# A change to a kernel

A Trainium2 kernel in raw Bass. Each change is traced through the code before it is run; then its result is given, and at the end why.

## The inputs

From the reference program:

~~~python
kernel_name = 'mk_cond_resid_d4_seqx_r8_0f8b9c'
~~~

The reference program's inputs, by name, type and shape:

~~~text
x: float32 [8, 128, 512]
itok_B_0_23: int32 [8]
itok_B_0_15: int32 [8]
itok_B_3_7: int32 [8]
itok_Bx16_0_63: int32 [8, 16]
itok_B_207_1644: int32 [8]
L0_cond_W: float32 [512, 512]
L0_cond_b: float32 [512]
L0_cond_lora_As: float32 [32, 512, 16]
L0_cond_lora_Bs: float32 [32, 16, 512]
L1_cond_weight: float32 [16, 512, 512]
L2_cond_A: float32 [8, 512, 16]
L2_cond_B: float32 [8, 16, 512]
L3_cond_Wq: float32 [4096, 512]
L3_cond_Wk: float32 [1024, 512]
L3_cond_Wv: float32 [1024, 512]
L3_cond_Wo: float32 [512, 4096]
L3_cond_q_norm_w: float32 [128]
L3_cond_k_norm_w: float32 [128]
L3_cond_k_cache: float32 [64, 32, 8, 128]
L3_cond_v_cache: float32 [64, 32, 8, 128]
~~~

## The kernel

This version passes the check below. Parts that the changes do not touch are left out, as marked.

~~~python
from contextlib import ExitStack
import numpy as np
import concourse.bass as bass
from concourse import mybir
ALU = mybir.AluOpType
ACT = mybir.ActivationFunctionType
F32 = mybir.dt.float32
F32R = mybir.dt.float32r
I32 = mybir.dt.int32
P = 128
B = 8
HID = 512
# ... lines 13 to 15 left out
HQ, HK, D = 32, 8, 128
GROUP = HQ // HK
PAGES, PSIZE, NPP = 64, 32, 16
CACHE = NPP * PSIZE
CCH = CACHE // P
CH = CCH + 1
KEYS = CACHE + P
ROWS_PER_PAGE = PSIZE // CCH
UNITS = HK * B
# ... lines 25 to 33 stand in the diff
LORA_SCALE = 2.0
NEG = -1e30
# ... lines 36 to 41 left out
def build(nc, x, x_t, ids0, ids1, ids2, table, lens, w0_t, bias0, lora_a, lora_b, w1_t, w2_b, w2_a,
          w_qkvo, q_norm, k_norm, k_rows, v_rows, inv_freq, row_in_table, ident_in, out):
    ctx = ExitStack()
    with ctx:
        def sem(name):
            return ctx.enter_context(nc.semaphore(name))
        def sb(name, shape, dt=F32, scope=ctx):
            return scope.enter_context(nc.sbuf_tensor(name, shape, dt))
        def pb(name, shape, scope=ctx):
# ... lines 51 to 60 left out
        pos = sb("pos", [P, CACHE])
        len_f = sb("len_f", [P, B])
        row_id = sb("row_id", [P, UNITS], I32)
        neg_half = sb("neg_half", [P, GROUP + 1])
        x_s = sb("x_s", [P, 2, HID], F32R)
        k_raw = sb("k_raw", [P, CCH * D])
# ... lines 67 to 73 stand in the diff
        w_rounded = sem("w_rounded")
        x_s_in, k_in, v_in = sem("x_s_in"), sem("k_in"), sem("v_in")
# ... lines 76 to 81 left out
        def weight_high(copy, chunk, raw):
            return copy(w_hi_flat[:, bass.ds(w_home(chunk), WCH)], raw)
        def weight_low(chunk, raw):
            hi = w_hi_flat[:, bass.ds(w_home(chunk), WCH)]
            lo = w_lo_flat[:, bass.ds(w_home(chunk), WCH)]
            return nc.gpsimd.tensor_tensor(lo, raw, hi.bitcast(F32), ALU.subtract)
        with ExitStack() as p1:
# ... lines 89 to 137 left out
            def psem(name):
                return ctx.enter_context(nc.semaphore(name))
            w0_in = [psem(f"w0_in_{k}") for k in range(KT)]
            ids_in, other_ids_in, bias_in, ident_in_place = (psem(s) for s in ("ids_in", "other_ids_in", "bias_in", "ident_in_place"))
            x_in, xt_in, ab0_in, w1_in, ab2_in = (
                [psem(f"{name}_{which}") for which in ("even", "odd")] for name in ("x_in", "xt_in", "ab0_in", "w1_in", "ab2_in"))
            ones_set = psem("ones_set")
            w0_hi_out, w0_lo_out = psem("w0_hi_out"), psem("w0_lo_out")
            xt_hi_out, xt_lo_out = psem("xt_hi_out"), psem("xt_lo_out")
            base_done, h0_done, h0_out, l0_done, x1_out = (psem(s) for s in ("base_done", "h0_done", "h0_out", "l0_done", "x1_out"))
            t1_done, t1_out, l1_done, x2_out = (psem(s) for s in ("t1_done", "t1_out", "l1_done", "x2_out"))
            t2_done, t2_out, h2_done, h2_out = (psem(s) for s in ("t2_done", "t2_out", "h2_done", "h2_out"))
            l2_done, x3_out, y_out, t3_done = (psem(s) for s in ("l2_done", "x3_out", "y_out", "t3_done"))
            t3_hi, t3_lo, xt_stored = (psem(s) for s in ("t3_hi", "t3_lo", "xt_stored"))
            tab8_set, pool_step, arg_set, trig_done, tables_set = (
                psem(s) for s in ("tab8_set", "pool_step", "arg_set", "trig_done", "tables_set"))
            w_first_in = [psem(f"w_first_in_{which}") for which in ("even", "odd")]
            def one(t, at):
                return t[bass.ds(at, 1)].rearrange("a p k r -> p (a k) r") if len(t.shape) == 4 else t[bass.ds(at, 1)].rearrange("a p c -> (a p) c")
        with ExitStack() as p2:
            mask = sb("mask", [P, KEYS], scope=p2)
            rot_a = sb("rot_a", [P, GROUP + 1, D], scope=p2)
            rot_b = sb("rot_b", [P, GROUP + 1, D], scope=p2)
            rot = sb("rot", [P, GROUP + 1, D], scope=p2)
            key_sum = sb("key_sum", [P, D], scope=p2)
            junk = sb("junk", [P, GROUP + 1, D], scope=p2)
            sq = sb("sq", [P, GROUP + 1], scope=p2)
# ... lines 165 to 184 stand in the diff
            ps_q = pb("ps_q", [P, 512], p2)
            ps_kv = pb("ps_kv", [P, 512], p2)
            ps_o1 = pb("ps_o1", [P, 512], p2)
            ps_o = (ps_o0, ps_o1)
            def psem(name):
                return ctx.enter_context(nc.semaphore(name))
            mask_set = psem("mask_set")
            q_proj, kv_proj = psem("q_proj"), psem("kv_proj")
            sq_done, var_done, rstd_done, gain_done = (psem(s) for s in ("sq_done", "var_done", "rstd_done", "gain_done"))
            key_rotated = psem("key_rotated")
            q_rotated, q_summed, key_summed, key_scaled, rot_turned = (
                psem(s) for s in ("q_rotated", "q_summed", "key_summed", "key_scaled", "rot_turned"))
            qt_hi_out, qt_lo_out = psem("qt_hi_out"), psem("qt_lo_out")
# ... lines 198 to 204 stand in the diff
            MIDDLE = KEYS - (512 - P)
            CUTS = ((KEYS - MIDDLE, KEYS), (0, KEYS - MIDDLE)), ((0, MIDDLE), (MIDDLE, KEYS))
# ... lines 207 to 222 stand in the diff
                @block.sync
                def _(sp):
                    def first_input(i, s, first=False):
                        e, at = 2 * i + s, slot(s)
                        if not first:
                            sp.wait_ge(l0_done, e - 1)
                            sp.nop(nofuse=True)
# ... lines 230 to 282 left out
                    def next_input(u):
                        sp.wait_ge(kv_proj, u)
                        sp.nop(nofuse=True)
                        sp.dma_start(x_s[:, :, :].bitcast(F32), xt_dram[bass.ds(u & 7, 1), :, :, :].rearrange("a p s c -> p (a s) c")).then_inc(x_s_in, 16)
                    def next_weights(n):
# ... lines 288 to 307 stand in the diff
                    def store_out(u):
                        sp.wait_ge(y_added, u + 1)
# ... lines 310 to 321 stand in the diff
                    next_input(1)
                    next_weights(0)
                    sp.wait_ge(xt_stored, 16 * B)
                    step(0, True, True, False, first=True)
                    with sp.Fori(1, UNITS - AHEAD - 1) as n:
# ... lines 327 to 336 stand in the diff
                @block.gpsimd
                def _(pool):
                    steps = [0]
                    def step(ins):
                        steps[0] += 1
                        ins.then_inc(pool_step, 1)
                        pool.wait_ge(pool_step, steps[0])
# ... lines 344 to 375 left out
                    for row, row_set, raw, rows, arrived in ((k_row, k_row_set, k_raw, k_rows, k_in), (v_row, v_row_set, v_raw, v_rows, v_in)):
                        nc.gpsimd.tensor_copy(row[:, :], row_id[:, 0:1]).then_inc(row_set, 1)
                        pool.wait_ge(row_set, 1)
                        nc.gpsimd.indirect_dma_start(
                            raw[:, :], None, rows, bass.IndirectOffsetOnAxis(row[:, 0:1], axis=0)).then_inc(arrived, 16)
                    def load_chunk(j, at):
                        pool.dma_start(w_raw[:, at, :], one(w_qkvo, 2 * j + at)).then_inc(w_first_in[at], 16)
                    def split_chunk(j, at):
                        c = 2 * j + at
                        pool.wait_ge(w_first_in[at], 16 * (j + 1))
                        pool.nop(nofuse=True)
                        weight_high(nc.gpsimd.tensor_copy, c, w_raw[:, at, :]).then_inc(w_rounded, 1)
                        pool.wait_ge(w_rounded, c + 1)
# ... lines 389 to 405 stand in the diff
                        nc.gpsimd.tensor_copy(row[:, :], row_id[:, bass.ds(u, 1)]).then_inc(row_set, 1)
                        pool.wait_ge(row_set, u + 1)
                        pool.nop(nofuse=True)
                        nc.gpsimd.indirect_dma_start(
                            raw[:, :], None, rows, bass.IndirectOffsetOnAxis(row[:, 0:1], axis=0)).then_inc(arrived, 16)
                    def next_keys(u):
                        pool.wait_ge(kc_turned, u)
                        gather(u, k_row, k_row_set, k_raw, k_rows, k_in)
# ... lines 414 to 423 stand in the diff
                        nc.gpsimd.tensor_tensor(rstd[:, :], var[:, :], neg_half[:, :], ALU.pow).then_inc(rstd_done, 1)
                    def move_new_value(u, values):
                        pool.wait_ge(vn_out, u + 1)
                        if values:
# ... lines 428 to 434 stand in the diff
                                next_values(n - 1)
# ... lines 436 to 457 stand in the diff
                def _(act):
                    def copy(dst, src):
                        return nc.scalar.activation(dst, src, ACT.Copy)
                    act.dma_start(ids[:, 0, :], ids0).then_inc(ids_in, 16)
                    def input_high(i, s, first=False):
# ... lines 463 to 465 left out
                        copy(xbt_hi[:, :], xbt[:, slot(s), :]).then_inc(xt_hi_out, 1)
# ... lines 467 to 471 left out
                    def first_turned(e, first=False):
# ... lines 473 to 475 left out
                        copy(x1t[:, :], ps_t1[:, :]).then_inc(t1_out, 1)
                    def second_turned(e, first=False):
# ... lines 478 to 480 left out
                        copy(x2t[:, :], ps_t2[:, :]).then_inc(t2_out, 1)
                    def second_low_rank(e, first=False):
# ... lines 483 to 485 left out
                        copy(h2[:, :], ps_h2[0:RANK, 0:P]).then_inc(h2_out, 1)
                    def third_turned(e, first=False):
# ... lines 488 to 490 left out
                        copy(x3t[:, 0, :], ps_t3[:, :]).then_inc(t3_hi, 1)
# ... lines 492 to 511 left out
                    for k in range(KT):
                        act.wait_ge(w0_in[k], 16)
                        copy(w0_hi[:, k, :], w0_raw[:, k, :]).then_inc(w0_hi_out, 1)
# ... lines 515 to 527 left out
                    def copy(dst, src):
                        return nc.scalar.activation(dst, src, ACT.Copy)
                    def square(src, h):
                        nc.scalar.activation(junk[:, h, :], src, ACT.Square, accum_out=sq[:, h:h + 1]).then_inc(sq_done, 1)
                    def query_squares(u, heads, first=False):
                        act.wait_ge(q_rotated, u + 1)
                        if not first:
                            act.wait_ge(var_done, u)
                        for h in heads:
                            square(ps_q[:, h * D:(h + 1) * D], h)
                    def key_squares(u):
                        act.wait_ge(kv_proj, u + 1)
                        square(ps_kv[:, 0:D], GROUP)
                    def scale_key(u):
                        act.wait_ge(key_summed, u + 1)
                        act.wait_ge(rstd_done, u + 1)
                        nc.scalar.activation(rot[:, GROUP, :], key_sum[:, :], ACT.Copy, scale=rstd[:, GROUP:GROUP + 1]).then_inc(key_scaled, 1)
                    def cached_high(u, first=False):
                        act.wait_ge(kc_turned, u + 1)
# ... lines 547 to 556 stand in the diff
                            act.wait_ge(out_proj, u)
# ... lines 558 to 564 stand in the diff
                        nc.scalar.activation(prob[:, h, :], prob[:, h, :], ACT.Exp, bias=low[:, h:h + 1], scale=-1.0,
                                             accum_out=total[:, h:h + 1]).then_inc(exp_done, 1)
# ... lines 567 to 579 stand in the diff
                            place_rest(n - 1, first=not head)
                        exps(n, 0)
# ... lines 582 to 600 stand in the diff
                    second_turned(B - 1)
                    query_squares(0, range(GROUP), first=True)
                    key_squares(0)
                    new_value(0, first=True)
# ... lines 605 to 621 stand in the diff
                def _(pe):
# ... lines 623 to 706 left out
                    def weight_rows(unit, at, size):
                        home = ((unit >> 3) & 1) * WCOLS + at
                        return w_hi_flat[:, bass.ds(home, size)], w_lo_flat[:, bass.ds(home, size)]
                    def project(dst, u, at, size, products=range(3 * KT)):
                        for i in products:
                            k = i // 3
                            w, w_rest = weight_rows(u, k * WQKV + at, size)
# ... lines 714 to 728 stand in the diff
                        for c in range(CCH):
                            mm = nc.tensor.transpose(ps_x[:, c * P:(c + 1) * P], k_raw[:, c * D:(c + 1) * D], ident[:, :])
                        mm.then_inc(kc_turned, 1)
                    def turn_rotated(u):
                        pe.wait_ge(q_summed, u + 1)
                        pe.wait_ge(key_scaled, u + 1)
                        for h in range(GROUP):
                            nc.tensor.transpose(ps_q[:, h * P:(h + 1) * P], rot[:, h, :], ident[:, :])
                        nc.tensor.transpose(ps_kv[:, 2 * D:3 * D], rot[:, GROUP, :], ident[:, :]).then_inc(rot_turned, 1)
                    def score_pair(n, pair):
                        pe.wait_ge(low_done, GROUP * n + 2 * pair)
                        heads = 2 * pair, 2 * pair + 1
                        def part(h, piece):
                            lo, hi = CUTS[h % 2][piece]
                            q = qt_hi[:, h * P:(h + 1) * P], qt_lo[:, h * P:(h + 1) * P]
                            return three(ps_s[:, score_slot(h) + lo:score_slot(h) + hi], q,
                                         (keys_of(kt_hi, n, lo, hi), keys_of(kt_lo, n, lo, hi)), True, True)
                        for h in heads:
                            part(h, 0)
                        for h in heads:
                            part(h, 1).then_inc(scores, 1)
                    def values(u, first=False):
                        pe.wait_ge(v_in, 16 * (u + 1))
                        pe.wait_ge(vn_moved, u + 1)
                        pe.wait_ge(pt_in, 16 * NB * (u + 1))
                        if not first:
                            pe.wait_ge(ot_lo_out, 2 * u)
                        for pair in (0, 1):
                            if pair == 1 and not first:
                                pe.wait_ge(y_added, u)
                            for c in range(CH):
                                v = v_raw[:, c * D:(c + 1) * D] if c < CCH else v_new[:, :]
                                mm = nc.tensor.matmul(ps_o[pair][:, 0:PAIR], v, turned_probs(c, pair),
                                                      start=c == 0, stop=c == CH - 1)
                            mm.then_inc(pv_done, 1)
                    def put_out(u):
                        pe.wait_ge(ot_lo_out, 2 * u + 2)
                        for h in range(GROUP):
# ... lines 767 to 786 stand in the diff
                    project_queries(0, first=True)
                    project_new_key(0, first=True)
# ... lines 789 to 793 left out
                    turn_rotated(0)
                    pe.wait_ge(x3_out, B)
                    pe.wait_ge(t3_lo, B - 1)
# ... lines 797 to 805 stand in the diff
                @block.vector
                def _(dve):
                    def rest(dst, src, high):
                        return nc.vector.tensor_tensor(dst, src, high.bitcast(F32), ALU.subtract)
                    def input_low(i, s):
                        dve.wait_ge(xt_hi_out, 2 * i + s + 1)
                        rest(xbt_lo[:, :], xbt[:, slot(s), :], xbt_hi[:, :]).then_inc(xt_lo_out, 1)
                    def third_turned(e):
                        dve.wait_ge(t3_hi, e + 1)
                        rest(x3t[:, 1, :], ps_t3[:, :], x3t[:, 0, :]).then_inc(t3_lo, 1)
# ... lines 816 to 827 left out
                    def keep_sum(e):
                        dve.wait_ge(x3_out, e + 1)
                        nc.vector.tensor_copy(y[:, bass.ds(e, 1), :].rearrange("p a c -> p (a c)"), x3[:, :]).then_inc(y_out, 1)
# ... lines 831 to 856 left out
                    for k in range(KT):
                        dve.wait_ge(w0_hi_out, k + 1)
                        rest(w0_lo[:, k, :], w0_raw[:, k, :], w0_hi[:, k, :]).then_inc(w0_lo_out, 1)
# ... lines 860 to 876 left out
                    def rest(dst, src, high):
                        return nc.vector.tensor_tensor(dst, src, high.bitcast(F32), ALU.subtract)
# ... lines 879 to 886 left out
                    def rotate_queries(u, first=False):
                        dve.wait_ge(q_proj, u + 1)
                        if not first:
                            dve.wait_ge(q_summed, u)
                        q = ps_q[:, :].rearrange("p (h d) -> p h d", h=GROUP)
                        nc.vector.tensor_tensor(rot_a[:, 0:GROUP, :], q, cos_q[:, bass.ds(u & 7, 1), :].broadcast_to([P, GROUP, D]), ALU.mult)
                    def rotate_queries_rest(u):
                        q = ps_q[:, :].rearrange("p (h d) -> p h d", h=GROUP)
                        for here, there, sines in halves(u, sin_q, GROUP):
                            ins = nc.vector.tensor_tensor(rot_b[:, 0:GROUP, here], q[:, :, there], sines, ALU.mult)
                        ins.then_inc(q_rotated, 1)
                    def variances(u, first=False):
                        dve.wait_ge(sq_done, (GROUP + 1) * (u + 1))
                        dve.wait_ge(vn_out, u + 1)
                        if not first:
                            dve.wait_ge(rstd_done, u)
                        nc.vector.tensor_scalar(var[:, :], sq[:, :], 1.0 / D, EPS, ALU.mult, ALU.add).then_inc(var_done, 1)
                    def rotate_key(u, first=False):
                        if not first:
                            dve.wait_ge(key_scaled, u)
                        key = ps_kv[:, 0:D].rearrange("p (h d) -> p h d", h=1)
                        nc.vector.tensor_tensor(rot_a[:, GROUP:, :], key, cos_k[:, bass.ds(u & 7, 1), :], ALU.mult)
                        for here, there, sines in halves(u, sin_k, 1):
                            ins = nc.vector.tensor_tensor(rot_b[:, GROUP:, here], key[:, :, there], sines, ALU.mult)
                        ins.then_inc(key_rotated, 1)
                        dve.wait_ge(key_rotated, u + 1)
                        nc.vector.tensor_tensor(key_sum[:, :], rot_a[:, GROUP, :], rot_b[:, GROUP, :], ALU.add).then_inc(key_summed, 1)
                    def gains(u, first=False):
                        dve.wait_ge(rstd_done, u + 1)
                        nc.vector.tensor_scalar(q_gain[:, :], rstd[:, 0:GROUP], -SCALE, None, ALU.mult).then_inc(gain_done, 1)
                    def weights_high(n):
                        dve.wait_ge(w_raw_in, 16 * (n + 1))
                        weight_high(nc.vector.tensor_copy, n + AHEAD, w_raw[:, 0, :]).then_inc(w_rounded, 1)
                    def cached_low(u):
                        dve.wait_ge(kc_hi_out, u + 1)
# ... lines 922 to 927 stand in the diff
                        dve.wait_ge(ot_hi_out, 2 * u + pair + 1)
                        half = slice(pair * PAIR, (pair + 1) * PAIR)
                        rest(ot_lo[:, half], ps_o[pair][:, 0:PAIR], ot_hi[:, half]).then_inc(ot_lo_out, 1)
                    def lowest(n, h):
                        dve.wait_ge(scores, GROUP * n + h + 1)
                        dve.nop(nofuse=True)
                        nc.vector.tensor_tensor_reduce(
                            out=prob[:, h, :], in0=ps_s[:, score_slot(h):score_slot(h) + KEYS], in1=mask[:, :], scale=q_gain[:, h:h + 1], scalar=3.0e38,
                            op0=ALU.add, op1=ALU.min, accum_out=low[:, h:h + 1]).then_inc(low_done, 1)
                    def inverse(n, h):
                        dve.wait_ge(exp_done, GROUP * n + h + 1)
                        nc.vector.reciprocal(inv[:, h:h + 1], total[:, h:h + 1]).then_inc(inv_done, 1)
                    def add_out(u):
                        dve.wait_ge(out_proj, u + 1)
                        yb = y[:, bass.ds(u & 7, 1), :].rearrange("p a c -> p (a c)")
                        nc.vector.tensor_tensor(yb, ps_o1[:, :], yb, ALU.add).then_inc(y_added, 1)
                    def turn_blocks(n, h, first=False):
# ... lines 945 to 958 stand in the diff
                        if weights:
# ... lines 960 to 985 stand in the diff
                            dve.wait_ge(low_done, GROUP * (n + 1))
                            set_mask(n + 1)
                    dve.wait_ge(tables_set, 1)
                    rotate_queries(0, first=True)
                    rotate_queries_rest(0)
                    rotary_tables(wk_row, wk_signed, cos_k, sin_k)
                    variances(0, first=True)
                    dve.wait_ge(tables_set, 2)
                    rotate_key(0, first=True)
                    dve.wait_ge(x2_out, B)
# ... lines 996 to 1014 stand in the diff
                    out_low(UNITS - 1, 1)
                    add_out(UNITS - 1)
# ... lines 1017 to 1074 left out
~~~

## The check

Each version is built for the chip and then run in the instruction-level simulator with its race detector on. The run must end, and the outputs must be finite and agree with the reference within bounds. A version can fail by a data race, a semaphore race, a deadlock, NaN or inf, wrong values, a read of memory that it has not written, or a refusal by the build. The simulator fills memory that was never written with NaN and refuses most reads of bytes that still belong to an earlier tile. The race detector takes semaphore waits and drains, with what follows from them, as order. Queue order serves between TensorE's matmuls and transposes, except in the row-tile case below; on another engine it does not order a compute instruction's write after an earlier compute instruction's read, whatever the distance. It also counts as data races, when nothing orders them, two engines on one PSUM bank and 32-partition quadrant, reads included; two matmuls from different row tiles of one tiling mode into one bank and quadrant; and two Pool instructions in which different Q7 cores both read or both write the same 16 partitions, the cores being counted from each operand's start partition. A wait on an engine's compute instruction covers its earlier compute instructions. Most reads of SBUF or PSUM bytes last written under another tensor's name are refused, padding included.

## Change 1, to the kernel above

~~~diff
--- before.py
+++ after.py
@@ -25,9 +25,11 @@
 WQKV = GROUP * D + 2 * D
 WCOLS = KT * WQKV + GROUP * HID
 WCH = WCOLS // B
-AHEAD = B + 1
+AHEAD = B + 2
 BLOCK = 32
 NB = P // BLOCK
+PLANES = GROUP + 1
+ROT_PLANE = 2
 THETA = 10000.0
 EPS = 1e-06
 SCALE = 1.0 / float(np.sqrt(D))
@@ -67,7 +69,7 @@
         v_raw = sb("v_raw", [P, CCH * D])
         k_row = sb("k_row", [P, 1], I32)
         v_row = sb("v_row", [P, 1], I32)
-        blocks_dram = nc.dram_tensor("blocks_placed", [2 * NB, BLOCK, NB, CH * 2 * BLOCK], F32).ap()
+        blocks_dram = nc.dram_tensor("blocks_placed", [PLANES * NB, BLOCK, NB, CH * BLOCK], F32).ap()
         xt_dram = nc.dram_tensor("xt_split", [B, P, 2, HID], F32).ap()
         w_raw_in = sem("w_raw_in")
         w_split = sem("w_split")
@@ -165,20 +167,20 @@
             var = sb("var", [P, GROUP + 1], scope=p2)
             rstd = sb("rstd", [P, GROUP + 1], scope=p2)
             q_gain = sb("q_gain", [P, GROUP], scope=p2)
+            low = sb("low", [P, GROUP], scope=p2)
+            total = sb("total", [P, GROUP], scope=p2)
+            inv = sb("inv", [P, GROUP], scope=p2)
             kt_hi = sb("kt_hi", [P, 2 * KEYS], F32R, scope=p2)
             kt_lo = sb("kt_lo", [P, 2 * KEYS], F32R, scope=p2)
             qt_hi = sb("qt_hi", [P, GROUP * P], F32R, scope=p2)
             qt_lo = sb("qt_lo", [P, GROUP * P], F32R, scope=p2)
-            v_next = sb("v_next", [P, 2 * D], scope=p2)
+            v_next = sb("v_next", [P, 4 * D], scope=p2)
             v_new = sb("v_new", [P, D], scope=p2)
             prob = sb("prob", [P, GROUP, KEYS], scope=p2)
-            blocks = sb("blocks", [P, 2, NB, CH, 2, BLOCK], scope=p2)
-            prob_t = sb("prob_t", [P, NB * CH * GROUP * BLOCK], scope=p2)
+            blocks = sb("blocks", [P, PLANES, NB, CH, BLOCK], scope=p2)
+            prob_t = sb("prob_t", [P, PLANES * NB * CH * BLOCK], scope=p2)
             ot_hi = sb("ot_hi", [P, GROUP * P], F32R, scope=p2)
             ot_lo = sb("ot_lo", [P, GROUP * P], F32R, scope=p2)
-            low = sb("low", [P, GROUP], scope=p2)
-            total = sb("total", [P, GROUP], scope=p2)
-            inv = sb("inv", [P, GROUP], scope=p2)
             ps_s = pb("ps_s", [P, 3 * 512], p2)
             ps_x = pb("ps_x", [P, 512], p2)
             ps_o0 = pb("ps_o0", [P, 512], p2)
@@ -198,7 +200,7 @@
             kc_turned, kc_hi_out, kc_lo_out = psem("kc_turned"), psem("kc_hi_out"), psem("kc_lo_out")
             vn_out, vn_moved = psem("vn_out"), psem("vn_moved")
             scores, low_done, exp_done, inv_done, prob_done = (psem(s) for s in ("scores", "low_done", "exp_done", "inv_done", "prob_done"))
-            blocks_turned = psem("blocks_turned")
+            blocks_turned, rot_blocked = psem("blocks_turned"), psem("rot_blocked")
             blocks_out, pt_in = psem("blocks_out"), psem("pt_in")
             pv_done, ot_hi_out, ot_lo_out = psem("pv_done"), psem("ot_hi_out"), psem("ot_lo_out")
             out_proj, y_added, out_in = psem("out_proj"), psem("y_added"), psem("out_in")
@@ -207,16 +209,25 @@
             def keys_of(kt, u, lo, hi):
                 return kt[:, bass.ds((u & 1) * KEYS + lo, hi - lo)]
             PAIR = 2 * P
+            def plane(h):
+                return h if h < ROT_PLANE else h + 1
+            placed = prob_t[:, :].rearrange("p (h a c q) -> p h a c q", h=PLANES, a=NB, c=CH)
             def turned_probs(c, pair):
-                return prob_t[:, :].rearrange("p (t a c h q) -> p t h a c q", t=2, a=NB, c=CH, h=2)[:, pair, :, :, c, :]
-            def send_blocks(issuer, pair):
-                issuer.dma_start(blocks_dram[pair * NB:(pair + 1) * NB, :, :, :].rearrange("a i j r -> (a i) (j r)"),
-                                 blocks[:, pair, :, :, :, :].rearrange("p j c h q -> p (j c h q)")).then_inc(blocks_out, 16)
+                return placed[:, plane(2 * pair):plane(2 * pair) + 2, :, c, :]
+            placed_queries = placed[:, ROT_PLANE, :, 0:GROUP, :].rearrange("p a c q -> p c a q")
+            placed_key = placed[:, ROT_PLANE, :, GROUP, :]
+            def as_blocks(queries):
+                return queries.rearrange("p (c a q) -> p c a q", c=GROUP, a=NB)
+            def as_key_blocks(key):
+                return key.rearrange("p (a q) -> p a q", a=NB)
+            def send_blocks(issuer, lo, hi):
+                issuer.dma_start(blocks_dram[lo * NB:hi * NB, :, :, :].rearrange("(h a) i j r -> (a i) h (j r)", h=hi - lo),
+                                 blocks[:, lo:hi, :, :, :].rearrange("p h j c q -> p h (j c q)")).then_inc(blocks_out, 16)
             def place_rows(issuer, j):
-                issuer.dma_start(prob_t[j * BLOCK:(j + 1) * BLOCK, :].rearrange("p (a r) -> p a r", a=2 * NB),
+                issuer.dma_start(prob_t[j * BLOCK:(j + 1) * BLOCK, :].rearrange("p (a r) -> p a r", a=PLANES * NB),
                                  blocks_dram[:, :, j, :].rearrange("a i r -> i a r")).then_inc(pt_in, 16)
             def next_value(u):
-                return v_next[:, bass.ds((u & 1) * D, D)]
+                return v_next[:, bass.ds((u & 3) * D, D)]
             def score_slot(h):
                 return P + (h % 2) * KEYS
             with nc.Block() as block:
@@ -288,20 +299,25 @@
                         sp.wait_ge(w_split, n + AHEAD)
                         sp.nop(nofuse=True)
                         sp.dma_start(w_raw[:, 0, :], w_qkvo[bass.ds(n + AHEAD, 1), :, :].rearrange("a p c -> p (a c)")).then_inc(w_raw_in, 16)
-                    def place_blocks(n, first=False):
+                    def place_blocks(n, ahead=True, first=False):
                         sp.wait_ge(blocks_turned, GROUP * n + 2)
                         sp.nop(nofuse=True)
+                        if ahead:
+                            sp.wait_ge(rot_blocked, n + 1)
+                            sp.nop(nofuse=True)
                         if not first:
                             sp.wait_ge(pt_in, 16 * NB * n)
                             sp.nop(nofuse=True)
-                        send_blocks(sp, 0)
+                        send_blocks(sp, 0, ROT_PLANE + 1)
                         sp.wait_ge(blocks_turned, GROUP * (n + 1))
                         sp.nop(nofuse=True)
-                        send_blocks(sp, 1)
+                        send_blocks(sp, ROT_PLANE + 1, PLANES)
                         sp.wait_ge(blocks_out, 32 * (n + 1))
                         sp.nop(nofuse=True)
                         if not first:
                             sp.wait_ge(pv_done, 2 * n)
+                            sp.nop(nofuse=True)
+                            sp.wait_ge(qt_lo_out, n + 2 if ahead else UNITS)
                             sp.nop(nofuse=True)
                         for j in range(NB // 2):
                             place_rows(sp, j)
@@ -310,12 +326,16 @@
                         sp.nop(nofuse=True)
                         sp.dma_start(out[bass.ds(u & 7, 1), :, :].rearrange("a p c -> p (a c)"),
                                      y[:, bass.ds(u & 7, 1), :].rearrange("p a c -> p (a c)")).then_inc(out_in, 16)
-                    def step(n, inputs, weights, finished, first=False):
+                    def step(n, inputs, weights, finished, ahead=True, first=False):
+                        if first:
+                            next_input(n + 2)
+                        if weights and first:
+                            next_weights(n + 1)
                         if inputs:
-                            next_input(n + 2)
-                        if weights:
+                            next_input(n + 3)
+                        if weights and not first:
                             next_weights(n + 1)
-                        place_blocks(n, first)
+                        place_blocks(n, ahead, first)
                         if finished:
                             store_out(n - 2)
                     sp.wait_ge(xt_stored, 32)
@@ -327,10 +347,11 @@
                         step(n, True, True, False)
                     with sp.Fori(UNITS - AHEAD - 1, UNITS - B + 2) as n:
                         step(n, True, False, False)
-                    with sp.Fori(UNITS - B + 2, UNITS - 2) as n:
+                    with sp.Fori(UNITS - B + 2, UNITS - 3) as n:
                         step(n, True, False, True)
-                    step(UNITS - 2, False, False, True)
-                    step(UNITS - 1, False, False, True)
+                    step(UNITS - 3, False, False, True)
+                    step(UNITS - 2, False, False, True, ahead=False)
+                    step(UNITS - 1, False, False, True, ahead=False)
                     store_out(UNITS - 2)
                     store_out(UNITS - 1)
                     sp.wait_ge(out_in, 16 * B)
@@ -389,17 +410,14 @@
                         weight_low(c, w_raw[:, at, :]).then_inc(w_split, 1)
                     load_chunk(0, 0)
                     load_chunk(0, 1)
-                    with pool.Fori(0, (AHEAD - 1) // 2 - 1) as j:
+                    with pool.Fori(0, AHEAD // 2 - 1) as j:
                         for at in (0, 1):
                             split_chunk(j, at)
                             pool.wait_ge(w_split, 2 * j + at + 1)
                             pool.nop(nofuse=True)
                             load_chunk(j + 1, at)
                     split_chunk(AHEAD // 2 - 1, 0)
-                    pool.wait_ge(w_split, AHEAD - 2)
-                    load_chunk(AHEAD // 2, 0)
                     split_chunk(AHEAD // 2 - 1, 1)
-                    split_chunk(AHEAD // 2, 0)
                     def gather(u, row, row_set, raw, rows, arrived):
                         pool.wait_ge(arrived, 16 * u)
                         pool.nop(nofuse=True)
@@ -414,10 +432,10 @@
                     def next_values(u):
                         pool.wait_ge(pv_done, 2 * u)
                         gather(u, v_row, v_row_set, v_raw, v_rows, v_in)
-                    def sum_queries(u, first=False):
+                    def sum_queries(u, turned=None):
                         pool.wait_ge(q_rotated, u + 1)
-                        if not first:
-                            pool.wait_ge(rot_turned, u)
+                        if turned is not None:
+                            pool.wait_ge(rot_turned, turned)
                         nc.gpsimd.tensor_tensor(rot[:, 0:GROUP, :], rot_a[:, 0:GROUP, :], rot_b[:, 0:GROUP, :], ALU.add).then_inc(q_summed, 1)
                     def norm_factors(u):
                         pool.wait_ge(var_done, u + 1)
@@ -428,7 +446,7 @@
                             pool.wait_ge(pv_done, 2 * u)
                         pool.nop(nofuse=True)
                         nc.gpsimd.tensor_copy(v_new[:, :], next_value(u)).then_inc(vn_moved, 1)
-                    def step(n, weights, keys, last, first=False, second=False):
+                    def step(n, weights, keys, ahead, first=False, second=False):
                         if not first:
                             move_new_value(n - 1, not second)
                             if not second:
@@ -436,22 +454,26 @@
                         if weights:
                             pool.wait_ge(w_rounded, n + AHEAD + 1)
                             weight_low(n + AHEAD, w_raw[:, 0, :]).then_inc(w_split, 1)
-                        if not last:
-                            sum_queries(n + 1)
-                            norm_factors(n + 1)
-                        if keys:
+                        if first:
+                            sum_queries(1, turned=1)
+                            norm_factors(1)
+                            next_keys(2)
+                        if ahead:
+                            sum_queries(n + 2, turned=2 if first else None)
+                            norm_factors(n + 2)
+                        if keys and not first:
                             next_keys(n + 2)
-                    sum_queries(0, first=True)
+                    sum_queries(0)
                     norm_factors(0)
                     next_keys(1)
-                    step(0, True, True, False, first=True)
-                    step(1, True, True, False, second=True)
+                    step(0, True, True, True, first=True)
+                    step(1, True, True, True, second=True)
                     with pool.Fori(2, UNITS - AHEAD) as n:
-                        step(n, True, True, False)
+                        step(n, True, True, True)
                     with pool.Fori(UNITS - AHEAD, UNITS - 2) as n:
-                        step(n, False, True, False)
+                        step(n, False, True, True)
                     step(UNITS - 2, False, False, False)
-                    step(UNITS - 1, False, False, True)
+                    step(UNITS - 1, False, False, False)
                     move_new_value(UNITS - 1, True)
                     next_values(UNITS - 1)
                 @block.scalar
@@ -547,10 +569,15 @@
                         if not first:
                             act.wait_ge(scores, GROUP * (u - 1))
                         copy(keys_of(kt_hi, u, 0, CACHE), ps_x[:, :]).then_inc(kc_hi_out, 1)
-                    def rotated_high(u):
+                    def first_rotated_high(u):
                         act.wait_ge(rot_turned, u + 1)
                         copy(qt_hi[:, :], ps_q[:, :])
                         copy(keys_of(kt_hi, u, CACHE, KEYS), ps_kv[:, 2 * D:3 * D]).then_inc(qt_hi_out, 1)
+                    def rotated_high(u):
+                        act.wait_ge(pt_in, 16 * NB * (u - 1))
+                        act.wait_ge(scores, GROUP * u)
+                        copy(as_blocks(qt_hi[:, :]), placed_queries)
+                        copy(as_key_blocks(keys_of(kt_hi, u, CACHE, KEYS)), placed_key).then_inc(qt_hi_out, 1)
                     def out_high(u, pair, first=False):
                         act.wait_ge(pv_done, 2 * u + pair + 1)
                         if not first:
@@ -558,7 +585,7 @@
                         copy(ot_hi[:, pair * PAIR:(pair + 1) * PAIR], ps_o[pair][:, 0:PAIR]).then_inc(ot_hi_out, 1)
                     def new_value(u, first=False):
                         if not first:
-                            act.wait_ge(vn_moved, u - 1)
+                            act.wait_ge(vn_moved, u - 3)
                         copy(next_value(u), ps_kv[:, D:2 * D]).then_inc(vn_out, 1)
                     def exps(n, h):
                         act.wait_ge(low_done, GROUP * n + h + 1)
@@ -567,13 +594,18 @@
                     def normalize(n, h):
                         act.wait_ge(inv_done, GROUP * n + h + 1)
                         nc.scalar.activation(prob[:, h, :], prob[:, h, :], ACT.Copy, scale=inv[:, h:h + 1]).then_inc(prob_done, 1)
-                    def place_rest(n, first=False):
+                    def place_rest(n, ahead=True, first=False):
                         act.wait_ge(blocks_out, 32 * (n + 1))
                         if not first:
                             act.wait_ge(pv_done, 2 * n)
+                            act.wait_ge(qt_lo_out, n + 2 if ahead else UNITS)
                         for j in range(NB // 2, NB):
                             place_rows(act, j)
-                    def step(n, last, head=True, out=True, first=False):
+                    def query_norms(u, first=False):
+                        query_squares(u, range(GROUP))
+                        key_squares(u)
+                        new_value(u, first=first)
+                    def step(n, last, head=True, out=True, first=False, second=False, ahead=True):
                         if head:
                             out_high(n - 2, 1, first=first)
                         if out:
@@ -582,19 +614,27 @@
                         exps(n, 1)
                         normalize(n, 0)
                         normalize(n, 1)
-                        if not last:
-                            query_squares(n + 1, range(GROUP))
-                            key_squares(n + 1)
-                            new_value(n + 1, first=not out)
+                        if not out:
+                            query_norms(n + 1, first=True)
+                        elif ahead:
+                            query_norms(n + 2, first=not head)
                         exps(n, 2)
                         exps(n, 3)
-                        if not last:
+                        if not out:
                             scale_key(n + 1)
+                        elif ahead:
+                            scale_key(n + 2)
                         normalize(n, 2)
                         normalize(n, 3)
                         if not last:
                             cached_high(n + 1, first=not out)
-                            rotated_high(n + 1)
+                            if out:
+                                rotated_high(n + 1)
+                            else:
+                                first_rotated_high(n + 1)
+                        if not out:
+                            query_norms(n + 2, first=True)
+                            scale_key(n + 2)
                         if out:
                             out_high(n - 1, 0, first=not head)
                     store(B - 2)
@@ -605,17 +645,18 @@
                     second_low_rank(B - 1)
                     cached_high(0, first=True)
                     scale_key(0)
-                    rotated_high(0)
+                    first_rotated_high(0)
                     third_turned(B - 1)
                     store(B - 1)
                     step(0, False, head=False, out=False)
                     step(1, False, head=False)
                     step(2, False, first=True)
-                    with act.Fori(3, UNITS - 1) as n:
+                    with act.Fori(3, UNITS - 2) as n:
                         step(n, False)
-                    step(UNITS - 1, True)
+                    step(UNITS - 2, False, ahead=False)
+                    step(UNITS - 1, True, ahead=False)
                     out_high(UNITS - 2, 1)
-                    place_rest(UNITS - 1)
+                    place_rest(UNITS - 1, ahead=False)
                     out_high(UNITS - 1, 0)
                     out_high(UNITS - 1, 1)
                 @block.tensor
@@ -714,15 +755,19 @@
                             mm = nc.tensor.matmul(dst, x_s[:, int(i % 3 == 2), k * P:(k + 1) * P], w_rest if i % 3 == 1 else w,
                                                   start=i == 0, stop=i == 3 * KT - 1)
                         return mm
-                    def project_queries(u, first=False):
+                    def project_queries(u, first=False, turned=False):
                         pe.wait_ge(x_s_in, 16 * (u + 1))
                         if not first:
                             pe.wait_ge(w_split, ((u >> 3) << 3) + B)
+                            pe.wait_ge(q_rotated, u)
+                            pe.wait_ge(sq_done, (GROUP + 1) * u)
+                        if turned:
                             pe.wait_ge(qt_lo_out, u)
                         project(ps_q[:, :], u, 0, GROUP * D).then_inc(q_proj, 1)
                     def project_new_key(u, first=False):
                         if not first:
                             pe.wait_ge(vn_out, u)
+                            pe.wait_ge(key_rotated, u)
                         project(ps_kv[:, 0:2 * D], u, GROUP * D, 2 * D).then_inc(kv_proj, 1)
                     def turn_cached(u):
                         pe.wait_ge(k_in, 16 * (u + 1))
@@ -767,20 +812,27 @@
                             ot = ot_hi[:, h * P:(h + 1) * P], ot_lo[:, h * P:(h + 1) * P]
                             mm = three(ps_o1[:, :], ot, weight_rows(u, KT * WQKV + h * HID, HID), h == 0, h == GROUP - 1)
                         mm.then_inc(out_proj, 1)
-                    def step(n, last, out=True, pv=True):
+                    def step(n, last, out=True, pv=True, ahead=True):
                         pe.wait_ge(qt_lo_out, n + 1)
                         pe.wait_ge(kc_lo_out, n + 1)
                         score_pair(n, 0)
+                        if not pv:
+                            project_queries(n + 1, turned=True)
+                        elif ahead:
+                            project_queries(n + 2)
+                        score_pair(n, 1)
+                        if not pv:
+                            project_new_key(n + 1)
+                        elif ahead:
+                            project_new_key(n + 2)
                         if not last:
-                            project_queries(n + 1)
-                        score_pair(n, 1)
-                        if not last:
-                            project_new_key(n + 1)
                             turn_cached(n + 1)
                         if out:
                             put_out(n - 2)
-                        if not last:
+                        if not pv:
                             turn_rotated(n + 1)
+                            project_queries(n + 2, turned=True)
+                            project_new_key(n + 2)
                         if pv:
                             values(n - 1, first=not out)
                     pe.wait_ge(w_split, B)
@@ -797,9 +849,10 @@
                     turn(ps_t3, x3, t3_done)
                     step(0, False, out=False, pv=False)
                     step(1, False, out=False)
-                    with pe.Fori(2, UNITS - 1) as n:
+                    with pe.Fori(2, UNITS - 2) as n:
                         step(n, False)
-                    step(UNITS - 1, True)
+                    step(UNITS - 2, False, ahead=False)
+                    step(UNITS - 1, True, ahead=False)
                     put_out(UNITS - 2)
                     values(UNITS - 1)
                     put_out(UNITS - 1)
@@ -922,6 +975,11 @@
                         rest(keys_of(kt_lo, u, 0, CACHE), ps_x[:, :], keys_of(kt_hi, u, 0, CACHE)).then_inc(kc_lo_out, 1)
                     def rotated_low(u):
                         dve.wait_ge(qt_hi_out, u + 1)
+                        rest(as_blocks(qt_lo[:, :]), placed_queries, as_blocks(qt_hi[:, :]))
+                        rest(as_key_blocks(keys_of(kt_lo, u, CACHE, KEYS)), placed_key,
+                             as_key_blocks(keys_of(kt_hi, u, CACHE, KEYS))).then_inc(qt_lo_out, 1)
+                    def first_rotated_low(u):
+                        dve.wait_ge(qt_hi_out, u + 1)
                         rest(qt_lo[:, :], ps_q[:, :], qt_hi[:, :])
                         rest(keys_of(kt_lo, u, CACHE, KEYS), ps_kv[:, 2 * D:3 * D], keys_of(kt_hi, u, CACHE, KEYS)).then_inc(qt_lo_out, 1)
                     def out_low(u, pair):
@@ -945,14 +1003,19 @@
                         dve.wait_ge(prob_done, GROUP * n + h + 1)
                         if h == 0 and not first:
                             dve.wait_ge(blocks_out, 32 * n)
-                        nc.vector.transpose(blocks[:, h // 2, :, :, h % 2, :].rearrange("p j c q -> p c j q"),
+                        nc.vector.transpose(blocks[:, plane(h), :, :, :].rearrange("p j c q -> p c j q"),
                                             prob[:, h, :].rearrange("p (c j k) -> p c j k", c=CH, j=NB)).then_inc(blocks_turned, 1)
-                    def step(n, weights, last, head=True, out=True, first=False):
+                    def turn_rotated(u):
+                        dve.wait_ge(q_summed, u + 1)
+                        dve.wait_ge(key_scaled, u + 1)
+                        nc.vector.transpose(blocks[:, ROT_PLANE, :, :, :].rearrange("p j c q -> p c j q"),
+                                            rot[:, :, :].rearrange("p c (j k) -> p c j k", j=NB)).then_inc(rot_blocked, 1)
+                    def step(n, weights, last, head=True, out=True, ahead=True):
                         if head:
                             out_low(n - 2, 1)
                         dve.wait_ge(mask_set, n + 1)
                         dve.wait_ge(gain_done, n + 1)
-                        if not first:
+                        if out:
                             dve.wait_ge(blocks_turned, GROUP * n)
                         lowest(n, 0)
                         lowest(n, 1)
@@ -960,26 +1023,40 @@
                             weights_high(n)
                         inverse(n, 0)
                         inverse(n, 1)
-                        if not last:
-                            rotate_queries(n + 1)
-                            rotate_queries_rest(n + 1)
+                        u = n + 2 if out else n + 1
+                        if ahead:
+                            rotate_queries(u)
+                            rotate_queries_rest(u)
                         lowest(n, 2)
                         lowest(n, 3)
-                        turn_blocks(n, 0, first)
-                        if not last:
-                            variances(n + 1)
-                            rotate_key(n + 1)
+                        turn_blocks(n, 0, not out)
+                        if out and not last:
+                            dve.wait_ge(low_done, GROUP * (n + 1))
+                            gains(n + 1)
+                        if ahead:
+                            variances(u)
+                            rotate_key(u)
                         turn_blocks(n, 1)
                         inverse(n, 2)
                         inverse(n, 3)
+                        if out and ahead:
+                            turn_rotated(u)
                         if head:
                             add_out(n - 2)
                         turn_blocks(n, 2)
                         turn_blocks(n, 3)
                         if not last:
                             cached_low(n + 1)
-                            rotated_low(n + 1)
-                            gains(n + 1)
+                            if out:
+                                rotated_low(n + 1)
+                            else:
+                                first_rotated_low(n + 1)
+                                gains(n + 1)
+                                rotate_queries(n + 2)
+                                rotate_queries_rest(n + 2)
+                                variances(n + 2)
+                                rotate_key(n + 2)
+                                turn_rotated(n + 2)
                         if out:
                             out_low(n - 1, 0)
                         if not last:
@@ -996,19 +1073,20 @@
                     third_sum(B - 1, slot(B - 1))
                     gains(0)
                     cached_low(0)
-                    rotated_low(0)
+                    first_rotated_low(0)
                     keep_sum(B - 1)
                     third_turned(B - 1)
                     dve.wait_ge(y_out, B)
                     nc.vector.memset(mask[:, CACHE:], 0.0)
                     set_mask(0)
-                    step(0, True, False, head=False, out=False, first=True)
+                    step(0, True, False, head=False, out=False)
                     step(1, True, False, head=False)
                     with dve.Fori(2, UNITS - AHEAD) as n:
                         step(n, True, False)
-                    with dve.Fori(UNITS - AHEAD, UNITS - 1) as n:
+                    with dve.Fori(UNITS - AHEAD, UNITS - 2) as n:
                         step(n, False, False)
-                    step(UNITS - 1, False, True)
+                    step(UNITS - 2, False, False, ahead=False)
+                    step(UNITS - 1, False, True, ahead=False)
                     out_low(UNITS - 2, 1)
                     add_out(UNITS - 2)
                     out_low(UNITS - 1, 0)
~~~

### Trace

1. The diff, in order.
- AHEAD goes 9 to 10. PLANES=5 and ROT_PLANE=2 are new.
- `blocks_dram` is [20,32,4,160].
- `low`, `total`, `inv` move earlier. `v_next` doubles to 4*D. `blocks` and `prob_t` get 3200 floats each. `rot_blocked` is new.
- Helpers: `plane`, `placed`, `as_blocks`; `send_blocks` takes a plane range; `v_next` is indexed by u&3.
- SP: inputs three ahead, extra waits in `place_blocks`, new loop ends.
- Pool: prologue of 10 chunks, `sum_queries` and `norm_factors` two ahead.
- ACT: `rotated_high` reads `prob_t`, norms two ahead, `vn_moved` wait at u-3.
- PE: projections two ahead, `turn_rotated` only for units 0 and 1.
- DVE: `turn_rotated` into plane 2, `gains` moved, loops end at 62.

2. Prologue weights. Pool's loop runs j=0..3: it splits chunks 0..7 and loads 2..9. The two trailing splits take 8 and 9, with `w_first_in` at 80 each. `w_split` ends at 10 = AHEAD. DVE rounds chunk n+10 and Pool waits `w_rounded` n+11. The last weighted trip is 53, chunk 63; SP's last `next_weights(53)` loads chunk 63. The counts agree.

3. Does a chunk overwrite weights still in use? WCOLS=5120, WCH=640, and output weights start at column 3072. Chunk 16 (columns 0..640, slot 0) is written at trip 6. Unit 7, the last projection from slot 0, is projected at PE trip 5, and `weights_high(6)` follows `lowest(6,0)`, which needs scores issued after it. Chunk 20 (2560..3200) comes at trip 10; `put_out(7)` is at PE trip 9, before scores of 10. Unit 8 is projected at trip 6 and needs `w_split` 16, reached by chunk 15 in Pool trip 5. Closed.

4. `x_s`. SP trip 0 issues inputs 2 and 3, waiting `kv_proj` 2 and 3. Both projections are in PE trip 0 and need nothing from `place_blocks(0)`. A middle trip issues n+3 after `kv_proj` n+3. The last is n=60, unit 63. Stores run from n=58 (unit 56) to 63 (unit 61), then 62 and 63.

5. PSUM reuse. `project_queries(u)` waits `q_rotated` u and `sq_done` 5u, covering both readers of `ps_q`. For units 1 and 2 it also waits `qt_lo_out` u, since the transposes sit there. `project_new_key(u)` waits `vn_out` u and `key_rotated` u, covering ACT and DVE on `ps_kv`. Within a unit, `variances` waits `vn_out` u+1 before DVE reads `ps_kv`, so ACT has left the bank. `turn_cached(n+1)` rewrites `ps_x` after the trip's opening wait on `kc_lo_out` n+1.

6. Statistics. Could `norm_factors(n+2)` overwrite `rstd` before `gains(n+1)` reads it? Pool waits `var_done` n+3, and DVE issues `gains(n+1)` just before `variances(n+2)`. ACT's `scale_key(n+1)` precedes `new_value(n+2)`, whose `vn_out` the variance waits for. `q_gain` is protected by `low_done` 4(n+1); in trip 0 the `qt_hi_out` wait follows ACT's wait on `low_done` 4. At n=62 `gains(63)` finds unit 63's factors from trip 61.

7. `rot`. Pool drops its `rot_turned` wait from unit 3. The reader is now DVE's `turn_rotated(u-1)`, before `rotate_queries_rest(u)`, whose `q_rotated` Pool awaits. ACT's plane is covered likewise by `key_summed`. `sum_queries(2, turned=2)` and ACT's earlier wait on `rot_turned` 2 cover PE's last read.

8. Layout. DVE's 32×32 transposes give blocks[i·32+k, h, j, c, q]. DRAM becomes [h·4+i, k, j, c·32+q]. `place_rows` gives prob_t[j·32+k, h, i, c, q]. The (a i) merge is regular: strides 20480 and 640. Plane 2 holds c = heads 0..3 and the key at 4; `p a c q -> p c a q` yields head·128+query, as `qt_hi` expects. `turned_probs` takes planes 0:2 and 3:5, 256 columns each. SBUF partitions come only from dim 0, which the Trainium skill's SBUF page demands. The DVE subtraction has three free dims at most. The skill's page on DVE scalar operands and state names three 3-D patterns for that layout, so this fits.

9. Plane 2 through DRAM. `turn_rotated(n+2)` follows `turn_blocks(n,0)`, which waited `blocks_out` 32n, so the previous send has finished. SP waits `rot_blocked` n+1. Trip n carries unit n+2, thus `rotated_high(u)` waits `pt_in` 64(u-1): unit 2 at 64, unit 63 at 3968, placed by trip 61. Rewriting at trip n waits `qt_lo_out` n+2, which covers ACT's and DVE's reads of unit n+1, plus `pv_done` 2n for PE. Trips 62 and 63 resend plane 2 unchanged and wait 64. SP waits `pt_in` 64n before new sends, so partial counts of two rounds cannot mix. The DMA page's full-count rule is respected.

10. `qt_hi` is single. `rotated_high(u)` waits `scores` 4u, the end of unit u-1. `first_rotated_high(1)` has `rot_turned` 2, issued by PE after `score_pair(0,1)`. `v_next` slot u&3 is rewritten after `vn_moved` u-3, the move of unit u-4; units 1..3 need no wait.

11. Is there a cycle? In trip n, PE projects n+2 before `score_pair(n,1)`; its input came from SP trip n-1. DVE rotates, ACT squares, Pool sums, ACT scales, DVE turns: all need only trip n events. `rotated_high(n+1)` needs place n-1, which needs `values(n-2)` at PE trip n-1, needing `y_added` n-2 from DVE trip n-1 and ACT's `place_rest(n-2)`. Each goes backward. Trip 0: `next_keys(2)` waits `kc_turned` 2, before PE's `turn_rotated(1)`. Trip 1's `place_rest(0)` gets `blocks_out` 32 after `turn_rotated(2)`, in trip 0. No cycle.

12. Space and overlap. Growth is 2560+2560+1024 = 6144 bytes. The visible tensors reach about 200 KB against 208 KiB, though lines are left out. The phase 1 tensors that share bytes with shifted phase 2 tensors (such as `kt_hi`, and by more `prob`) are left out too, so early writes such as `cached_high(0)` cannot be tested against them. No printed line shows a clash.

13. Weighing. No fault appears in the printed lines. The riskiest new access is the rewrite of `prob_t` plane 2 under ACT and DVE reads, closed by `sp.wait_ge(qt_lo_out, n + 2 if ahead else UNITS)` and ACT's twin. The remaining doubt is the hidden phase 1 layout. The forecast is a pass.

Verdict before the run: it passes the check (chance of passing: 77 in 100).

### Result

The version passed the check.

## Why change 1 passed

A near version failed with a data race:

~~~text
RaceCondition: Single-core race (core 0)
WRITE(q_gain) without proper synchronization with prior op READ(q_gain) which is DVE instruction #127, but this WRITE is only synchronized with DVE instructions through #120.
[cut]
~~~

From that version to this one:

~~~diff
--- before.py
+++ after.py
@@ -1030,7 +1030,8 @@
                         lowest(n, 2)
                         lowest(n, 3)
+                        turn_blocks(n, 0, not out)
                         if out and not last:
+                            dve.wait_ge(low_done, GROUP * (n + 1))
                             gains(n + 1)
-                        turn_blocks(n, 0, not out)
                         if ahead:
                             variances(u)
~~~

The easiest place to break was `q_gain`, a single buffer. The change moves `gains(n+1)` into mid-trip from trip 1 on, soon after the four `lowest(n, h)`, which read `q_gain` through `scale=q_gain[:, h:h + 1]`. The check's rule decides: on VectorE, queue order does not order a write after an earlier read. `dve.wait_ge(low_done, GROUP * (n + 1))` supplies that order, because `lowest` raises `low_done` once per head and the count 4(n+1) includes `lowest(n, 3)`.

The near version lacks this wait and issues `gains(n+1)` before `turn_blocks(n, 0, not out)`. Its message says the write of `q_gain` is unordered with a read at DVE #127, being synchronized only through #120. In the printed code only `gains` writes `q_gain` and only `lowest` reads it, so the pair is `gains` against a `lowest`. The waits in `inverse(n, 0)` and `inverse(n, 1)` cover heads 0 and 1 of the trip, which leaves heads 2 and 3 open. The wait inside `gains`, on `rstd_done` n+2, concerns factors that Pool produced a trip earlier, so it says nothing of these reads. Moving `turn_blocks(n, 0)` up alone was not run. Its `prob_done` wait reaches back only to the exps of heads 0 and 1, so it would not cover heads 2 and 3.

In the earlier kernel `gains(n+1)` stood late in the trip, behind the `qt_hi_out` wait. ACT raises that after `exps(n, 3)`, which waits `low_done` 4(n+1). Trip 0 still uses this path.

On a chip. No chip run of this version is shown, and a pass in the simulator leaves that open.

The trace in hindsight. The forecast was right. Step 6 decided it: it names `q_gain` and closes it with `low_done` 4(n+1), and gives trip 0 its separate cover through `qt_hi_out`. Step 13 ranks plane 2 of `prob_t` as the riskiest access; steps 8 and 9 close that with counts that recount correctly.

Step 11 has one false phrase, "all need only trip n events": `rotate_queries(n+2)` waits `q_summed` n+2, which Pool reaches in trip n-1. That points backward, so no cycle follows. Its clause that PE projects n+2 before `score_pair(n,1)` holds for the queries only: `project_new_key(n + 2)` comes after that pair, which is harmless here.

Step 12 rests on left-out lines: the total of "about 200 KB" and the phase 1 layout. The result settles that doubt for the build and the simulator. Step 3 relies on `w_home`, which is not printed.

To carry over. When a VectorE write to a single-buffered per-head scalar is moved up behind the instructions that read it, check for a wait whose count includes the last reader, since the check takes no order from the queue there.
